# Re-phasing of the edge loop on SP, ACT, PE and DVE, with the waits between it and the first MLP product narrowed

A Trainium2 kernel in raw Bass, reviewed for correctness before it was run.

## The reference

~~~python
import numpy as np
import jax
import jax.numpy as jnp
def _softmax(x, axis=-1):
    return jax.nn.softmax(x, axis=axis)
def _gelu(x):
    return jax.nn.gelu(x, approximate=True)
def _silu(x):
    return jax.nn.silu(x)
def _sigmoid(x):
    return jax.nn.sigmoid(x)
def _layernorm(x, axis=-1, eps=1e-05):
    m = jnp.mean(x, axis=axis, keepdims=True)
    v = jnp.var(x, axis=axis, keepdims=True)
    return (x - m) / jnp.sqrt(v + eps)
def _scatter_add(tgt, idx, src, axis=0):
    return tgt.at[idx].add(src)
def _segment_sum(src, seg, n):
    return jax.ops.segment_sum(src, seg, n)
kernel_name = 'mk_gnn_resnorm_d2_gnn_r8_c67527'
def setup_inputs(seed: int=0):
    np.random.seed(seed)
    _w = jnp.asarray
    def _rec_inputs():
        import jax
        import jax.numpy as jnp
        _gk = jax.random.key(seed)
        x = -0.000202 + 1 * jax.random.normal(jax.random.fold_in(_gk, 1), (6250, 128), jnp.float32)
        src = jax.random.randint(jax.random.fold_in(_gk, 2), (200000,), 0, 6250, jnp.int32)
        dst = jnp.minimum((6250 * jax.random.uniform(jax.random.fold_in(_gk, 3), (200000,)) ** 2.0).astype(jnp.int32), 49999)
        _o = jnp.argsort(dst, stable=True)
        src = src[_o]
        dst = dst[_o]
        edge_attr_64 = -0.000128692 + 0.999872 * jax.random.normal(jax.random.fold_in(_gk, 12), (200000, 64), jnp.float32)
        return (x, src, dst, edge_attr_64)
    x, src, dst, edge_attr_64 = _rec_inputs()
    def _L0_gnn_setup():
        import jax, jax.numpy as jnp
        import numpy as np
        N = 6250
        E = 80000
        F_NODE = 128
        F_EDGE = 64
        BN_EPS = 1e-05
        key = jax.random.key(seed)
        ks = jax.random.split(key, 13)
        def lin(k, fan_in, shape):
            b = 1.0 / np.sqrt(fan_in)
            return jax.random.uniform(k, shape, jnp.float32, -b, b)
        return {'node_feats': jax.random.normal(ks[0], (N, F_NODE), jnp.float32), 'edge_feats': jax.random.normal(ks[1], (E, F_EDGE), jnp.float32), 'src': jax.random.randint(ks[2], (E,), 0, N, jnp.int64), 'dst': jax.random.randint(ks[3], (E,), 0, N, jnp.int64), 'W_e': lin(ks[4], F_EDGE, (F_EDGE, F_NODE)), 'b_e': lin(ks[5], F_EDGE, (F_NODE,)), 'eps': jnp.zeros((1,), jnp.float32), 'W1': lin(ks[6], F_NODE, (F_NODE, 2 * F_NODE)), 'b1': lin(ks[7], F_NODE, (2 * F_NODE,)), 'gamma': jnp.ones((2 * F_NODE,), jnp.float32), 'beta': jnp.zeros((2 * F_NODE,), jnp.float32), 'W2': lin(ks[8], 2 * F_NODE, (2 * F_NODE, F_NODE)), 'b2': lin(ks[9], 2 * F_NODE, (F_NODE,))}
    _L0_gnn_all = _L0_gnn_setup()
    _L0_gnn_in = {k: v for k, v in _L0_gnn_all.items() if k in ('W_e', 'b_e', 'eps', 'W1', 'b1', 'gamma', 'beta', 'W2', 'b2')}
    del _L0_gnn_all
    def _L1_gnn_setup():
        import jax, jax.numpy as jnp
        import numpy as np
        N_NODES = 6250
        N_EDGES = 75000
        IN_DIM = 128
        HID = 128
        key = jax.random.key(seed)
        ks = jax.random.split(key, 8)
        x = jax.random.normal(ks[0], (N_NODES, IN_DIM), dtype=jnp.float32)
        edge_index = jax.random.randint(ks[1], (2, N_EDGES), 0, N_NODES, dtype=jnp.int64)
        def lin(k, fan_in, fan_out):
            s = 1.0 / np.sqrt(fan_in)
            kw, kb = jax.random.split(k)
            W = jax.random.uniform(kw, (fan_in, fan_out), jnp.float32, -s, s)
            b = jax.random.uniform(kb, (fan_out,), jnp.float32, -s, s)
            return (W, b)
        W0, b0 = lin(ks[2], IN_DIM, HID)
        W1, b1 = lin(ks[3], HID, HID)
        W2, b2 = lin(ks[4], HID, HID)
        return {'x': x, 'edge_index': edge_index, 'W0': W0, 'b0': b0, 'W1': W1, 'b1': b1, 'W2': W2, 'b2': b2}
    _L1_gnn_all = _L1_gnn_setup()
    _L1_gnn_in = {k: v for k, v in _L1_gnn_all.items() if k in ('W0', 'b0', 'W1', 'b1', 'W2', 'b2')}
    del _L1_gnn_all
    return {'x': x, 'src': src, 'dst': dst, 'edge_attr_64': edge_attr_64, 'L0_gnn_W_e': _L0_gnn_in['W_e'], 'L0_gnn_b_e': _L0_gnn_in['b_e'], 'L0_gnn_eps': _L0_gnn_in['eps'], 'L0_gnn_W1': _L0_gnn_in['W1'], 'L0_gnn_b1': _L0_gnn_in['b1'], 'L0_gnn_gamma': _L0_gnn_in['gamma'], 'L0_gnn_beta': _L0_gnn_in['beta'], 'L0_gnn_W2': _L0_gnn_in['W2'], 'L0_gnn_b2': _L0_gnn_in['b2'], 'L1_gnn_W0': _L1_gnn_in['W0'], 'L1_gnn_b0': _L1_gnn_in['b0'], 'L1_gnn_W1': _L1_gnn_in['W1'], 'L1_gnn_b1': _L1_gnn_in['b1'], 'L1_gnn_W2': _L1_gnn_in['W2'], 'L1_gnn_b2': _L1_gnn_in['b2']}
def reference(x, src, dst, edge_attr_64, L0_gnn_W_e, L0_gnn_b_e, L0_gnn_eps, L0_gnn_W1, L0_gnn_b1, L0_gnn_gamma, L0_gnn_beta, L0_gnn_W2, L0_gnn_b2, L1_gnn_W0, L1_gnn_b0, L1_gnn_W1, L1_gnn_b1, L1_gnn_W2, L1_gnn_b2):
    import jax
    import jax.numpy as jnp
    def _L0_gnn_ref(node_feats, edge_feats, src, dst, W_e, b_e, eps, W1, b1, gamma, beta, W2, b2):
        import jax, jax.numpy as jnp
        import numpy as np
        N = 6250
        E = 80000
        F_NODE = 128
        F_EDGE = 64
        BN_EPS = 1e-05
        n = node_feats.shape[0]
        e = edge_feats @ W_e + b_e
        m = jax.nn.relu(e + node_feats[src])
        agg = jax.ops.segment_sum(m, dst, num_segments=n)
        h = agg + (1.0 + eps) * node_feats
        z = h @ W1 + b1
        mu = jnp.mean(z, axis=0)
        var = jnp.mean(jnp.square(z - mu), axis=0)
        z = (z - mu) * jax.lax.rsqrt(var + BN_EPS) * gamma + beta
        z = jax.nn.relu(z)
        return z @ W2 + b2
    def _L1_gnn_ref(x, edge_index, W0, b0, W1, b1, W2, b2):
        import jax, jax.numpy as jnp
        import numpy as np
        N_NODES = 6250
        N_EDGES = 75000
        IN_DIM = 128
        HID = 128
        n = x.shape[0]
        loops = jnp.arange(n, dtype=edge_index.dtype)
        src = jnp.concatenate([edge_index[0], loops])
        dst = jnp.concatenate([edge_index[1], loops])
        deg = jax.ops.segment_sum(jnp.ones(src.shape[0], x.dtype), dst, num_segments=n)
        dinv = jnp.where(deg > 0, jax.lax.rsqrt(deg), 0.0)
        norm = dinv[src] * dinv[dst]
        def gcn_layer(h, W, b):
            hw = h @ W
            msg = hw[src] * norm[:, None]
            agg = jax.ops.segment_sum(msg, dst, num_segments=n)
            return agg + b
        h = x
        for W, b in ((W0, b0), (W1, b1), (W2, b2)):
            h = jax.nn.relu(gcn_layer(h, W, b))
        return h
    edge_index = jnp.stack([src, dst])
    x = _layernorm(x + _L0_gnn_ref(x, edge_attr_64, src, dst, L0_gnn_W_e, L0_gnn_b_e, L0_gnn_eps, L0_gnn_W1, L0_gnn_b1, L0_gnn_gamma, L0_gnn_beta, L0_gnn_W2, L0_gnn_b2), axis=-1)
    x = _layernorm(x + _L1_gnn_ref(x, edge_index, L1_gnn_W0, L1_gnn_b0, L1_gnn_W1, L1_gnn_b1, L1_gnn_W2, L1_gnn_b2), axis=-1)
    return x
_drawn_inputs = setup_inputs
def setup_inputs(seed=0):
    import zlib
    import numpy as np
    out = dict(_drawn_inputs(seed))
    spreads = {'L0_gnn_gamma': (1.0, 0.2), 'L0_gnn_beta': (0.0, 0.1)}
    factors = {'L0_gnn_b1': 64.0,
     'L1_gnn_W0': 8.0,
     'L1_gnn_b0': 8.0,
     'L1_gnn_W1': 6.159,
     'L1_gnn_b1': 3.551,
     'L1_gnn_W2': 2.772,
     'L1_gnn_b2': 3.028}
    for name, (base, spread) in spreads.items():
        noise = np.random.default_rng([zlib.crc32(name.encode()), seed]).standard_normal(out[name].shape)
        drawn = base * np.exp(spread * noise) if base else spread * noise
        out[name] = jnp.asarray(drawn.astype(out[name].dtype))
    for name, factor in factors.items():
        out[name] = (out[name] * factor).astype(out[name].dtype)
    return out
~~~

## The kernel before

This version passed the check below.

Parts that the change does not touch are left out, as marked.

~~~python
from contextlib import ExitStack
import concourse.bass as bass
from concourse import mybir
F32 = mybir.dt.float32
F32R = mybir.dt.float32r
BF16 = mybir.dt.bfloat16
F16 = mybir.dt.float16
U8 = mybir.dt.uint8
U16 = mybir.dt.uint16
I32 = mybir.dt.int32
ALU = mybir.AluOpType
ACT = mybir.ActivationFunctionType
AX_X = mybir.AxisListType.X
P = 128
J = 8
GE = P * J
W = 72
R = 4
D = 20
DP = D // 4
HP = 4
HQ = HP // 2
ROWP = HP + 2
XB = 5
RB = 24
LB = 4
RE = 2
RING = 4
BEHIND = 1
ENDS = "DAPDADAPDADAP"
TAKEN = 4
SLOTS = 3
ODD = 5
FLAG_STEP = 20
EARLY = 20
PC = 7
CB = 25
BY_DVE = 4
WIDE = 2
TOP12 = -4096
MAGIC = 12582912.0
NIBBLES = 0x0F0F
ONE_BITS = 127 * 2.0 ** 23
FIELD_BITS = 4 * 2.0 ** 23
FREE_COL = 500
DIAG_AT = 16
DIAG = 184
IN_TABLE = "the tables hold offsets of these banks and blocks, made from node numbers below N"
def cdiv(a, b):
    return -(-a // b)
def build(nc, E, x_flat, x_rows, x_cols, src_slots, src_chunks, dst_rows, dst_slots, dst_chunks, edge_cols, we_rows, be_row, par_cols,
          w1_rows, w2_rows, wg_rows, b2_row, out):
    N, F = out.shape
    FE = edge_cols.shape[1] // 2
    H = w1_rows.shape[1]
    NT = cdiv(N, P)
    NP = NT * P
    NL = N - (NT - 1) * P
    KW = cdiv(N, W)
    NA = max(NP, KW * W) + W
    G = cdiv(E, GE)
    GF = E // GE
    REST = E - GF * GE
    LASTJ = cdiv(REST, P)
    G1 = G - P
    CH = G * J
    NCHK = cdiv(E, P)
    HC = NT * DP
    HB = NT * D
    NBLK = cdiv(N, D)
    LOOPS = NBLK * D
    NPR = cdiv(E, 2 * P)
    PIECES = NT // PC
    NCB = cdiv(NBLK, CB)
    LASTC = N - CB * D * (NCB - 1)
    NB = cdiv(N, 512)
# ... lines 77 to 80 left out
    hws = nc.dram_tensor("hws_scratch", (NP, F), F32)
    x1s = nc.dram_tensor("x1_spill", (NP, F), F32)
    degs = nc.dram_tensor("degree_scratch", (NT, P), F32)
    tscr = nc.dram_tensor("table_scratch", (2 * P, 4 * HP), I32)
    adj = nc.dram_tensor("adjacency", (P, NBLK + 8, HB), U8)
    with ExitStack() as ctx:
        def sb(name, shape, dt=F32):
            return ctx.enter_context(nc.sbuf_tensor(name, shape, dt))
        def sem(name):
            return ctx.enter_context(nc.semaphore(name))
# ... lines 91 to 197 left out
        psE0 = ctx.enter_context(nc.psum_tensor("psE0", [P, J, P], F32))
        psA = ctx.enter_context(nc.psum_tensor("psA", [P, 5, 512], F32))
        psS = ctx.enter_context(nc.psum_tensor("psS", [P, 512], F32))
# ... lines 201 to 311 left out
        N_CONST = 9
        N_PAR = 4
        POOLE = [mybir.EngineType.Pool]
        SPE = [mybir.EngineType.SP]
        ACTE = [mybir.EngineType.Activation]
        PEE = [mybir.EngineType.PE]
        DVEE = [mybir.EngineType.DVE]
        STEP_E, STEP_O, STEP_C, STEP_V, STEP_S = range(5)
        def number(engines, ap, low, high):
            return nc.values_load(ap, engines=engines, min_val=low, max_val=high,
                                  skip_runtime_bounds_check_because=IN_TABLE)
        def numbers(engines, ap, low, high):
            return nc.values_load_multi_w_load_instructions(ap, engines=engines, min_val=low, max_val=high,
                                                            skip_runtime_bounds_check_because=IN_TABLE)[1]
# ... lines 326 to 348 left out
        def widen(q, b, t0, t1):
# ... lines 350 to 353 left out
            return to, fro
        def of_sources(slot, k0, k1, t0, t1):
            return counts[slot][:, k0:k1, :].rearrange("p k (h n) -> p (k h) n", h=2)[:, :, t0 * (D // 2):t1 * (D // 2)]
        def b_slot(q):
# ... lines 358 to 433 left out
        def general_sum_sp(sp):
            general_index_loads(sp, sem_s, False)
            sp.wait_ge(win_added, G)
            sp.dma_start(acc[:, 0, 0:NP], x_cols[:, :]).then_inc(sem_s["cols"], 16)
            def body(g, n):
                sp.wait_ge(sem_s["done"], g * KW + 1)
# ... lines 440 to 460 left out
        def general_sum_ve(ve):
# ... lines 462 to 466 left out
            ve.wait_ge(sem_s["cols"], 16)
            ve.tensor_scalar(acc[:, 0, 0:NP], acc[:, 0, 0:NP], one_eps[:, 0:1], None, ALU.mult).then_inc(sem_s["agg0"], 1)
            ve.wait_ge(sem_s["agg0"], 1)
            ve.wait_ge(sem_s["zero"], 1)
# ... lines 471 to 481 left out
        def general_layers_sp(sp):
# ... lines 483 to 486 left out
            for lay in range(3):
                for b in range(NB4):
                    n = min(4, NT - 4 * b)
                    sp.wait_ge(sem_g["row"], lay * NB4 + (b + 1))
                    sp.dma_start(hws[4 * b * P:(4 * b + n) * P, :].rearrange("(t p) f -> p t f", p=P),
                                 xn[:, 4 * b:4 * b + n, :]).then_inc(sem_g["table"], 16)
# ... lines 493 to 531 left out
        def general_layers_pe(pe):
# ... lines 533 to 541 left out
            for lay in range(3):
                if lay > 0:
                    pe.wait_ge(sem_g["h"], lay * NB)
                for b in range(NB4):
                    n = min(4, NT - 4 * b)
                    if b >= 2:
                        pe.wait_ge(sem_g["row"], lay * NB4 + (b - 1))
                    for t in range(n):
                        mm = pe.matmul(psT[b % 2][:, P * t:P * t + P], hT[:, P * (4 * b + t):P * (4 * b + t) + P],
# ... lines 551 to 573 left out
        def general_layers_ve(ve):
# ... lines 575 to 586 left out
            for lay in range(3):
                for b in range(NB4):
                    n = min(4, NT - 4 * b)
                    ve.wait_ge(sem_g["hw"], lay * NB4 + (b + 1))
                    if lay > 0 and b == 0:
                        ve.wait_ge(sem_g["table"], lay * 16 * NB4)
                    ve.tensor_tensor(xn[:, 4 * b:4 * b + n, :], psT[b % 2][:, 0:P * n].rearrange("p (a e) -> p a e", a=n),
                                     dinv_c[:, 4 * b:4 * b + n].unsqueeze(2).to_broadcast([P, n, F]), ALU.mult
                                     ).then_inc(sem_g["row"], 1)
                for b in range(NB):
                    n = min(512, NP - 512 * b)
                    ve.wait_ge(sem_g["self"], lay * NB + (b + 1))
                    ve.tensor_tensor(acc[:, 0, 512 * b:512 * b + n], psE[b % 2][:, 0:4, :].rearrange("p a e -> p (a e)")[:, 0:n],
# ... lines 600 to 604 left out
                for b in range(NB):
                    n = min(512, NP - 512 * b)
                    ve.tensor_tensor(acc[:, 0, 512 * b:512 * b + n], acc[:, 0, 512 * b:512 * b + n],
                                     dinv_r[:, 512 * b:512 * b + n], ALU.mult).then_inc(sem_g["scaled"], 1)
# ... lines 609 to 633 left out
        @block.sync
        def _(sp):
            sp.dma_start(idx[:, 0:EARLY, :], src_slots[:, 0:EARLY, :]).then_inc(idx_in[0], 16)
            for g in range(RE):
                load_ea(sp, g)
            sp.dma_start(idx[:, EARLY:G, :], src_slots[:, EARLY:G, :]).then_inc(idx_in[1], 16)
            sp.wait_ge(tab_ok, 1)
            sp.dma_start(tscr[:, :].rearrange("(t p) k -> p t k", p=P), tabi[:, :, :]).then_inc(tab_out, 16)
            sp.wait_ge(tab_out, 16)
            sp.dma_start(tab[0:1, :].rearrange("r (g i) -> r g i", i=3 * HP),
                         tscr[0:G, 0:3 * HP].rearrange("g (r i) -> r g i", r=1)).then_inc(tab_in, 16)
            for i in range(2):
                sp.dma_start(tab[1 + i:2 + i, 0:G * HQ].rearrange("r (g i) -> r g i", i=HQ),
                             tscr[0:G, 3 * HP + i * HQ:3 * HP + (1 + i) * HQ].rearrange("g (r i) -> r g i", r=1)).then_inc(tab_in, 16)
            sp.wait_ge(tab_in, 48)
            def store(w, at):
                sp.wait_ge(apart_ok, w + 1)
                if w >= 1:
                    sp.wait_ge(stored[(w - 1) % SLOTS], 16 * ((w - 1) // SLOTS + 1))
                sp.dma_start(adj[:, bass.ds(at, 2), :].rearrange("p a n -> p (a n)"),
                             full[:, w % SLOTS, :, :, :].rearrange("p b h n -> p (b h n)").bitcast(U8)).then_inc(stored[w % SLOTS], 16)
            for s in range(G + 1):
                if s + RE < G:
                    load_ea(sp, s + RE)
                if s == EARLY:
                    sp.wait_ge(lows_in, 2)
                    sp.dma_start(xn[:, :, :], x_rows[:, :, :]).then_inc(x_in, 16)
                if s >= 1:
                    at = numbers(SPE, tab[2:3, HQ * (s - 1):HQ * s], 0, NBLK + 6)
                    if s == G:
                        sp.sem_inc(tab_read, 1)
                    for i in range(HQ):
                        store(HQ * (s - 1) + i, at[i])
            either(sp, SPE, 0, general_sum_sp)
            sp.dma_start(degs[:, :], acc[0:1, 1, 0:NP].rearrange("o (t p) -> o t p", p=P)).then_inc(deg_out, 16)
            sp.wait_ge(deg_out, 16)
            sp.dma_start(degt[:, :], degs[:, :]).then_inc(deg_in, 16)
            for i in range(SLOTS):
                sp.wait_ge(stored[i], 16 * ((HQ * G + SLOTS - 1 - i) // SLOTS))
            for lay in range(3):
                for b in range(NCB):
                    q = unit(lay, b, 0)
                    if lay == 0 and b == 0:
                        sp.wait_ge(mlp_mm, NB)
                    elif lay == 0 and b == 1:
                        for r in range(NB4):
                            n = min(4, NT - 4 * r)
                            sp.wait_ge(x1_ok, r + 1)
                            sp.dma_start(x1s[4 * r * P:(4 * r + n) * P, :].rearrange("(t p) f -> p t f", p=P),
                                         xn[:, 4 * r:4 * r + n, :]).then_inc(x1_out, 16)
                        sp.wait_ge(o_mm, NB4)
                    if q >= 2 * PIECES:
                        sp.wait_ge(wide_ve, shares_ve(q - PIECES - 1))
                        sp.wait_ge(wide_act, q - PIECES)
                    nb = blocks_in(b)
                    sp.dma_start(counts[b_slot(q)][:, 0:nb, :], adj[:, CB * b + 2:CB * b + 2 + nb, :]).then_inc(a_in[b_slot(q)], 16)
                    if lay == 2 and b >= 3:
                        store_rows(sp, b - 3)
            for b in range(NCB - 3, NCB):
                store_rows(sp, b)
            for i in range(3):
                sp.wait_ge(e_out[i], 16 * ((NCB + 2 - i) // 3) + 16 * (i == (NCB - 1) % 3))
            either(sp, SPE, 1, general_layers_sp)
        @block.gpsimd
        def _(gp):
# ... lines 699 to 748 left out
        def _(act):
# ... lines 750 to 755 left out
            act.dma_start(dst_s, dst_slots[:, :, :]).then_inc(slots_in, 16)
            act.dma_start(acc[:, 0, 0:NP], x_cols[:, :]).then_inc(cols_in, 16)
            act.dma_start(w1[:, :], w1_rows[:, :]).then_inc(par_in, 16)
            act.dma_start(w2[:, :, :], w2_rows[:, :, :]).then_inc(par_in, 16)
            act.dma_start(wg[:, :, :], wg_rows[:, :, :]).then_inc(par_in, 16)
            act.dma_start(b2r[:, :], b2_row.partition_broadcast(P)).then_inc(par_in, 16)
            def rectify(g):
                n = columns(g)
                act.wait_ge(sum_ok, g + 1)
                act.activation(gath[:, g % R, 0:n, :], gath[:, g % R, 0:n, :], ACT.Relu).then_inc(msg_ok, 1)
            act.wait_ge(const_ok, N_CONST)
            act.activation(acc[:, 1, :], ones[:, 0:1].to_broadcast([P, NA]), ACT.Copy, scale=0.0).then_inc(deg0_ok, 1)
            act.activation(acc[:, 0, NP:NA], ones[:, 0:1].to_broadcast([P, NA - NP]), ACT.Copy, scale=0.0).then_inc(deg0_ok, 1)
            act.wait_ge(cols_par_in, 16)
            act.activation(one_eps[:, :], par[:, 9:10], ACT.Copy, bias=1.0).then_inc(eps_ok, 1)
            act.wait_ge(eps_ok, 1)
            act.wait_ge(cols_in, 16)
            act.activation(acc[:, 0, 0:NP], acc[:, 0, 0:NP], ACT.Copy, scale=one_eps[:, 0:1]).then_inc(agg0_ok, 1)
            rectify(0)
            def evacuate(w, at):
                act.wait_ge(chunk_mm, min(w + 1, NPR // 2))
                if w >= TAKEN:
                    act.wait_ge(apart_ok, w - TAKEN + 1)
                act.activation(taken[:, w % TAKEN, :, :], ring[:, bass.ds(at, 2 * HC)].rearrange("p (a n) -> p a n", a=ODD), ACT.Copy).then_inc(evac_ok, 1)
            def low_hots(s):
                if s == EARLY:
                    act.wait_ge(lows_in, 2)
                if s >= LB:
                    act.wait_ge(chunk_mm, HQ * (s - LB + 1))
                for q in range(min(J, NCHK - J * s)):
                    ins = act.activation(lows[:, s % LB, q, :], iota_c[:, 0:P], ACT.Abs, bias=low2[:, J * s + q:J * s + q + 1], scale=-1.0)
                ins.then_inc(off_ok, 1)
                act.wait_ge(off_ok, s + 1)
                n = min(J, NCHK - J * s)
                act.activation(lows[:, s % LB, 0:n, :], lows[:, s % LB, 0:n, :], ACT.Relu, bias=1.0, scale=-1.0).then_inc(low_ok, 1)
            act.wait_ge(lows_in, 1)
            for s in range(2):
                low_hots(s)
            act.wait_ge(tab_in, 48)
            for s in range(G):
                at = numbers(ACTE, tab[1:2, HQ * s:HQ * s + HQ], 0, (RING - 1) * 512)
                if s + 2 < G:
                    rectify(s + 1)
                evacuate(HQ * s, at[0])
                if s + 2 < G:
                    low_hots(s + 2)
                if s == G - 1:
                    rectify(s)
                evacuate(HQ * s + 1, at[1])
            either(act, ACTE, 0, general_sum_act)
            act.wait_ge(tab_read, 1)
            act.wait_ge(apart_ok, HQ * G)
            for b in range(NB):
                n = min(512, N - 512 * b)
                act.wait_ge(mlp_mm, b + 1)
                for h in range(2):
                    act.activation(z[:, h, 512 * b:512 * b + n], psE[b % 2][:, 4 * h:4 * h + 4, :].rearrange(
                        "p a e -> p (a e)")[:, 0:n], ACT.Identity, bias=cols[:, h:h + 1]).then_inc(z_ok, 1)
            act.wait_ge(bn_ok, 2)
            for h in range(2):
                act.activation(bn[:, h, 2:3], bn[:, h, 1:2], ACT.Sqrt, bias=tiny[:, 0:1]).then_inc(root_ok, 1)
            def rectified_bn(b):
                n = min(512, N - 512 * b)
                for h in range(2):
                    act.activation(z[:, h, 512 * b:512 * b + n], z[:, h, 512 * b:512 * b + n], ACT.Relu,
                                   bias=bn[:, h, 3:4], scale=bn[:, h, 2:3]).then_inc(y_ok, 1)
            def deviation(b):
                n = min(4, NT - 4 * b)
                act.wait_ge(ln_var, b + 1)
                act.activation(rstd[:, 4 * b:4 * b + n], mv[:, 4 * b:4 * b + n, 1], ACT.Sqrt, bias=tiny[:, 0:1]).then_inc(ln_dev, 1)
            def take_turned(b):
                n = min(4, NT - 4 * b)
                act.wait_ge(t_mm, b + 1)
                act.activation(hT[:, 512 * b:512 * b + P * n], psE[b % 2][:, 0:n, :].rearrange("p a e -> p (a e)"),
                               ACT.Copy).then_inc(t_ok, 1)
            def root_of_degrees(b):
                n = CB * D if b < NCB - 1 else LASTC
# ... lines 833 to 865 left out
            def high_half(lay, b):
                n = min(4, NT - 4 * b)
                act.wait_ge(d_cut, lay * NB4 + b + 1)
                if b == 0 and lay > 0:
                    act.wait_ge(wide_used2, lay * NCB * PIECES)
                act.activation(halves[:, 0, 4 * b:4 * b + n, :], cut[:, b % 2, 0:P * n].rearrange("p (a e) -> p a e", a=n),
# ... lines 872 to 877 left out
            for lay in range(3):
# ... lines 879 to 885 left out
                for b in range(1, NCB):
                    for c in range(PIECES):
                        widen_act(unit(lay, b, c), b)
                        if lay == 0 and c == min(3, PIECES - 1):
                            root_of_degrees(b)
                        if lay == 2 and b >= 2 and c == 1:
                            last_deviation(b - 2)
                        if c == min(2, PIECES - 1):
# ... lines 894 to 900 left out
            act.wait_ge(d_h, 3 * NCB)
            either(act, ACTE, 1, general_layers_act)
        @block.tensor
        def _(pe):
            def edge_product(g):
                pe.wait_ge(ea_in[g % RE], 16 * (g // RE + 1))
                if g >= 1:
                    pe.wait_ge(sum_ok, g)
                edge_columns(pe, g % RE, P, cdiv(columns(g), 4)).then_inc(edge_mm, 1)
            def window(s):
                n = P
                pe.wait_ge(msg_ok, s + 1)
                pe.wait_ge(hot_ok, s + 1)
                if s >= 2:
                    pe.wait_ge(win_added, s - 1)
                if s == FLAG_STEP:
                    pe.wait_ge(bad_ok, 1)
                    pe.transpose(flag_row, flag[:, 1:2], ident[:, :]).then_inc(over_mm, 1)
# ... lines 919 to 922 left out
            def chunk_pair(p, even_at, odd_at, clear_at):
                if p % HP == 0:
                    pe.wait_ge(low_ok, p // HP + 1)
                pe.wait_ge(chunk_ok, min(2 * p + 2, NCHK))
                w = p // 2
                if p % 2 == 0 and w > BEHIND:
                    pe.wait_ge(evac_ok, w - BEHIND)
                if p % 2 == 0:
                    pe.matmul(ring[:, FREE_COL:][:, bass.ds(clear_at, 1)], lows[:, (p // HP) % LB, 2 * p % J, :], ones_b[:, 0:1],
                              start=True, stop=True)
                for k in range(2 * p, min(2 * p + 2, NCHK)):
                    for half, at in enumerate((even_at, odd_at)):
                        mm = pe.matmul(ring[:, HC * half:][:, bass.ds(at, HC)], lows[:, (k // J) % LB, k % J, :], hot[:, k % RB, HC * half:HC * half + HC],
                                       start=(k < 1 and half < 1), stop=True, skip_group_check=(k >= 1 or half >= 1))
                if p % 2 == 1:
                    mm.then_inc(chunk_mm, 1)
            pe.wait_ge(base_ok, 2)
            for t in range(2):
                mm = pe.matmul(psS[:, P * t:P * t + P], ones[:, :], diag[:, t, :], start=True, stop=True)
            mm.then_inc(base_mm, 1)
            pe.wait_ge(we_in, 16)
            pe.wait_ge(edge_bias_ok, 1)
            edge_product(0)
            edge_product(1)
            pe.wait_ge(rel_ok, 2)
            pe.wait_ge(tab_in, 48)
            for s in range(G):
                row = 3 * HP * s
                at = numbers(PEE, tab[0:1, row:row + 3 * HP], 0, (RING - 1) * 512)
                if s < G - 1:
                    window(s)
                if s + 2 < G:
                    edge_product(s + 2)
                for i in range(min(HP, NPR - HP * s)):
                    chunk_pair(HP * s + i, at[i], at[HP + i], at[2 * HP + i])
            window(G - 1)
            pe.wait_ge(win_added, G)
            pe.wait_ge(evac_ok, HQ * G)
            pe.wait_ge(par_in, 16 * N_PAR)
            either(pe, PEE, 0, general_sum_pe)
            for b in range(NB):
                n = min(512, N - 512 * b)
                if b >= 2:
                    pe.wait_ge(z_ok, 2 * (b - 1))
                for h in range(2):
                    mm = pe.matmul(psE[b % 2][:, 4 * h:4 * h + 4, :].rearrange("p a e -> p (a e)")[:, 0:n],
                                   w1[:, P * h:P * h + P], acc[:, 0, 512 * b:512 * b + n], start=True, stop=True)
                mm.then_inc(mlp_mm, 1)
            def second_product(b):
                n = min(4, NT - 4 * b)
                pe.wait_ge(y_ok, min(2 * (b + 1), 2 * NB))
                if b >= 2:
                    pe.wait_ge(o_ok, b - 1)
                for t in range(4 * b, 4 * b + n):
                    m = min(P, N - P * t)
                    for h in range(2):
                        mm = pe.matmul(psT[b % 2][0:m, P * (t % 4):P * (t % 4) + P], z[:, h, P * t:P * t + m],
                                       w2[:, h, :], start=(h == 0), stop=(h == 1))
                mm.then_inc(o_mm, 1)
            def turned_rows(b):
                n = min(4, NT - 4 * b)
                pe.wait_ge(x1_ok, b + 1)
                if b >= 2:
                    pe.wait_ge(t_ok, b - 1)
# ... lines 987 to 1022 left out
            for lay in range(3):
                for b in range(2 if lay == 0 else 0, 3):
                    rows_times_weights(lay, b)
                for b in range(NCB):
# ... lines 1027 to 1030 left out
                    for c in range(PIECES):
                        if lay == 2 and b == 1 and c == 1:
                            pe.wait_ge(over_ok, 1)
                            pe.matmul(psS[:, 0:1], ones[:, :], flag[:, 2:3], start=True, stop=True)
                            pe.transpose(psA[0:1, 3, 0:P], flag[:, 0:1], ident[:, :]).then_inc(over_mm, 1)
                        if lay == 2 and b >= 1 and c == PIECES - 2:
                            last_turn(b - 1)
                        q = unit(lay, b, c)
                        for a in range(PC):
# ... lines 1040 to 1045 left out
                            elif a == BY_DVE:
                                pe.wait_ge(wide_act, q + 1)
                            if b == 0 and t % 4 == 0:
                                if t // 4 + 3 < NB4:
                                    rows_times_weights(lay, t // 4 + 3)
                                pe.wait_ge(d_split, lay * NB4 + (t // 4 + 1))
                                pe.wait_ge(d_high, lay * NB4 + (t // 4 + 1))
                            for half in range(2):
                                mm = pe.matmul(dest[:, 0:n], halves[:, half, t, :], wide[:, q % WIDE, a, 0:n],
                                               start=(t == 0 and half == 0), stop=True,
                                               skip_group_check=not (t == 0 and half == 0))
                            if a == BY_DVE - 1:
                                mm.then_inc(wide_used, 1)
# ... lines 1059 to 1063 left out
        def _(ve):
# ... lines 1065 to 1142 left out
            upper = second[:, :, 1:HP + 1]
            next_four = second[:, :, :].rearrange("p t (q two) -> p t q two", two=2)[:, :, 1:HQ + 1, 1]
            link(ve.scalar_tensor_tensor(odd[:, :, :], upper, -2.0, here_, ALU.mult, ALU.add))
            link(ve.tensor_tensor(bank[:, :, 0:HP], upper, odd[:, :, :], ALU.add))
            link(ve.tensor_copy(bank[:, :, HP:2 * HP], upper))
            link(ve.scalar_tensor_tensor(bank[:, :, 2 * HP:3 * HP], upper, 1.0, odd[:, :, :], ALU.add, ALU.add))
            link(ve.tensor_scalar(bank[:, :, 3 * HP:3 * HP + HQ], next_four, RING - 1.0, None, ALU.add))
            link(ve.tensor_scalar(round_of[:, :, :], bank[:, :, :], 1.0 / RING, 0.5 / RING - 0.5, ALU.mult, ALU.add))
            link(ve.tensor_scalar(round_of[:, :, :], round_of[:, :, :], MAGIC, None, ALU.add))
            link(ve.tensor_scalar(round_of[:, :, :], round_of[:, :, :], -MAGIC, None, ALU.add))
            link(ve.scalar_tensor_tensor(bank[:, :, :], round_of[:, :, :], -float(RING), bank[:, :, :], ALU.mult, ALU.add))
            link(ve.tensor_scalar(bank[:, :, :], bank[:, :, :], 512.0, None, ALU.mult))
            link(ve.tensor_copy(tabi[:, :, 0:3 * HP + HQ], bank[:, :, :]))
            ve.tensor_scalar(tabi[:, :, 3 * HP + HQ:4 * HP], next_four, 2.0, None, ALU.mult).then_inc(tab_ok, 1)
            ve.wait_ge(chunks_in, 32)
            for i in range(16):
# ... lines 1159 to 1168 left out
            def find_bad():
# ... lines 1170 to 1173 left out
                link(ve.tensor_scalar(t2, own, float(NPR - 1), None, ALU.is_equal))
                link(ve.scalar_tensor_tensor(t2, here_, float(NBLK - 2), t2, ALU.is_lt, ALU.mult))
                link(ve.tensor_tensor(t1, t1, t2, ALU.add))
                link(ve.tensor_scalar(t2, own, 0.0, None, ALU.is_equal))
# ... lines 1178 to 1182 left out
                ve.tensor_reduce(flag[:, 1:2], gmm[:, :, 2], AX_X, ALU.max).then_inc(bad_ok, 1)
            def raise_flag():
                ve.wait_ge(over_mm, 1)
                ve.wait_ge(win_mm, FLAG_STEP + 1)
                link(ve.tensor_reduce(flag[0:1, 3:4], flag_row, AX_X, ALU.max))
                link(ve.tensor_scalar(flag_i[0:1, 0:1], flag[0:1, 3:4], 0.0, None, ALU.is_gt))
            def add_rows(g):
                n = columns(g)
                ve.wait_ge(rows_in[g % R], 16 * J * (g // R) + 16 * n)
                ve.wait_ge(edge_mm, g + 1)
                ve.tensor_tensor(gath[:, g % R, 0:n, :], psE0[:, 0:n, :], gath[:, g % R, 0:n, :], ALU.add).then_inc(sum_ok, 1)
            def window_hot(g):
                n = P
                if g >= 2:
                    ve.wait_ge(win_mm, g - 1)
                ve.tensor_tensor(onehot[0:n, g % 2, :, :], rel[0:n, g, :].unsqueeze(2).to_broadcast([n, J, W]),
                                 iota_w[0:n, :].unsqueeze(1).to_broadcast([n, J, W]), ALU.is_equal).then_inc(hot_ok, 1)
            def window_held(g):
                n = P
                ve.wait_ge(hot_ok, g + 1)
                ve.tensor_reduce(held[0:n, g % 2, :], onehot[0:n, g % 2, :, :].rearrange("p j w -> p w j"), AX_X, ALU.add
                                 ).then_inc(held_ok, 1)
            def chunk_hot(k):
                if k >= RB:
                    ve.wait_ge(chunk_mm, (k - RB) // 4 + 1)
                ve.tensor_scalar(hot[:, k % RB, :], iota_r[:, :, 0:2 * HC // ODD], key[:, k:k + 1], scale[:, k:k + 1], ALU.is_equal, ALU.mult).then_inc(chunk_ok, 1)
            def take_apart(w):
                ve.wait_ge(evac_ok, w + 1)
                if w >= SLOTS:
                    ve.wait_ge(stored[w % SLOTS], 16 * (w // SLOTS))
                to, fro = full[:, w % SLOTS, :, :, :], taken_low[:, w % TAKEN, :, :]
                ve.tensor_scalar(to[:, :, 0, :], fro, NIBBLES, None, ALU.bitwise_and)
                ve.tensor_scalar(to[:, :, 1, :], fro, 4, NIBBLES, ALU.logical_shift_right, ALU.bitwise_and).then_inc(apart_ok, 1)
            def add_window(g, at):
                ve.wait_ge(win_mm, g + 1)
                ve.tensor_tensor(acc[:, :, bass.ds(at, W)], wins[g % 2], acc[:, :, bass.ds(at, W)], ALU.add).then_inc(win_added, 1)
            def add_last_bias(b):
                n = min(4, NT - 4 * b)
                m = P if b < NB4 - 1 else NL
                if b == 0:
                    ve.wait_ge(x_in, 16)
                    ve.wait_ge(par_in, 16 * N_PAR)
                ve.tensor_tensor(xn[0:m, 4 * b:4 * b + n, :], xn[0:m, 4 * b:4 * b + n, :],
                                 b2r[0:m, :].unsqueeze(1).to_broadcast([m, n, F]), ALU.add).then_inc(bias_ok, 1)
            def base_of(g):
                return number(DVEE, basei[0:1, g:g + 1], 0, N - 1)
            add_rows(0)
            window_hot(0)
            for i in range(J):
                chunk_hot(i)
            window_held(0)
            ve.wait_ge(agg0_ok, 1)
            ve.wait_ge(deg0_ok, 2)
            for s in range(G):
                if s >= 1:
                    at = base_of(s - 1)
                if s + 1 < G:
                    if s + 2 < G:
                        add_rows(s + 1)
                    window_hot(s + 1)
                    if s >= 1:
                        take_apart(2 * (s - 1))
                    for k in range(J * (s + 1), min(J * (s + 1) + 4, NCHK)):
                        chunk_hot(k)
                    window_held(s + 1)
                if s == G - 1:
                    add_rows(s)
                    for m in range(2 * (G - 2), 2 * (G - 1)):
                        take_apart(m)
                if s >= 2:
                    ve.wait_ge(win_added, s - 1)
                if s == FLAG_STEP + 1:
                    raise_flag()
                if s >= 1:
                    add_window(s - 1, at)
                if 1 <= s < G - 1:
                    take_apart(2 * (s - 1) + 1)
                if s >= 1 and s <= 16:
                    table_part(s - 1, EARLY * J, CH)
                if s == 6:
                    find_bad()
                if 24 <= s < 24 + NB4:
                    add_last_bias(s - 24)
                for k in range(J * (s + 1) + 4, min(J * (s + 2), NCHK)):
                    chunk_hot(k)
            at = base_of(G - 1)
            ve.wait_ge(win_added, G - 1)
            add_window(G - 1, at)
            ve.wait_ge(win_added, G)
            ve.engine_nop().then_inc(flag_ok, 1)
            for m in range(2 * (G - 1), 2 * G):
                take_apart(m)
            ve.wait_ge(apart_ok, 2 * G)
            either(ve, DVEE, 0, general_sum_ve)
            for b in range(NB):
                n = min(512, N - 512 * b)
                ve.wait_ge(z_ok, 2 * (b + 1))
                for h in range(2):
                    ve.bn_stats(stat2[:, h, b, :], z[:, h, 512 * b:512 * b + n]).then_inc(step, 1)
                    steps[0] += 1
            ve.wait_ge(step, steps[0])
            for h in range(2):
                ve.bn_aggr(bn[:, h, 0:2], stat2[:, h, :, :].rearrange("p b s -> p (b s)")).then_inc(bn_ok, 1)
            ve.wait_ge(root_ok, 2)
            for h in range(2):
                link(ve.reciprocal(bn[:, h, 2:3], bn[:, h, 2:3]))
                link(ve.tensor_tensor(bn[:, h, 2:3], bn[:, h, 2:3], cols[:, 2 + h:3 + h], ALU.mult))
                link(ve.tensor_tensor(bn[:, h, 3:4], bn[:, h, 0:1], bn[:, h, 2:3], ALU.mult))
                link(ve.tensor_tensor(bn[:, h, 3:4], cols[:, 4 + h:5 + h], bn[:, h, 3:4], ALU.subtract))
            ve.engine_nop().then_inc(bn_ok, 1)
            def residual_and_moments(b):
                n = min(4, NT - 4 * b)
# ... lines 1295 to 1313 left out
            def add_self_loops(load):
# ... lines 1315 to 1318 left out
                for t in range(lo // P, cdiv(hi, P)):
                    k0, k1 = max(lo, P * t) // D, cdiv(min(hi, P * t + P), D)
                    part = of_sources(load % 2, k0 - CB * b, k1 - CB * b, t, t + 1)
                    at = DIAG_AT + D * k0 - P * t
                    ins = ve.tensor_tensor(part, diagonal[:, at:at + D * (k1 - k0)].rearrange("p (k d) -> p k d", d=D // 2), part, ALU.add)
                ins.then_inc(looped, 1)
            ve.wait_ge(bias_ok, NB4)
# ... lines 1326 to 1350 left out
            def low_half(lay, b):
                n = min(4, NT - 4 * b)
                row = rowt[:, b % 2, 0:P * n]
                ve.wait_ge(d_hw, lay * NB4 + (b + 1))
                if lay > 0 and b == 0:
                    ve.wait_ge(d_h, lay * NCB)
                ve.tensor_tensor(row.rearrange("p (a e) -> p a e", a=n), psT[b % 2][:, 0:P * n].rearrange("p (a e) -> p a e", a=n),
                                 dinv_c[:, 4 * b:4 * b + n].unsqueeze(2).to_broadcast([P, n, F]), ALU.mult
                                 ).then_inc(d_taken, 1)
                ve.wait_ge(d_taken, lay * NB4 + (b + 1))
                if b >= 2:
                    ve.wait_ge(d_high, lay * NB4 + (b - 1))
                ve.tensor_scalar(cut[:, b % 2, 0:P * n].bitcast(I32), row.bitcast(I32), TOP12, None, ALU.bitwise_and
                                 ).then_inc(d_cut, 1)
                ve.wait_ge(d_cut, lay * NB4 + (b + 1))
                if lay == 0 and b == 0:
                    ve.wait_ge(x1_out, 16 * NB4)
                elif b == 0:
                    ve.wait_ge(wide_used2, lay * NCB * PIECES)
                ve.tensor_tensor(halves[:, 1, 4 * b:4 * b + n, :], row.rearrange("p (a e) -> p a e", a=n),
                                 cut[:, b % 2, 0:P * n].rearrange("p (a e) -> p a e", a=n), ALU.subtract
                                 ).then_inc(d_split, 1)
# ... lines 1373 to 1440 left out
def kernel(**inputs):
# ... lines 1442 to 1451 left out
    src, dst = (np.concatenate([a, np.tile(a[-64:], cdiv(more, 64))[:more]]) for a in (src, dst))
# ... lines 1453 to 1456 left out
    ends = np.concatenate([np.tile(dst[:1], 2 * P), dst, np.tile(dst[-64:], ((2 * P - groups) * GE + 2 * P) // 64)])
# ... lines 1458 to 1460 left out
    laid = dict(x_flat=x, x_rows=x.reshape(tiles, P, f).transpose(1, 0, 2), x_cols=x.T,
# ... lines 1462 to 1468 left out
                par_cols=np.concatenate([weight[k].reshape(-1, P).T for k in ("L0_gnn_b1", "L0_gnn_gamma", "L0_gnn_beta",
                                                                              "L1_gnn_b0", "L1_gnn_b1", "L1_gnn_b2")]
                                        + [np.tile(weight["L0_gnn_eps"], (P, 1))], axis=1),
# ... lines 1472 to 1474 left out
    for name, value in laid.items():
        arrays[f"in_{name}"] = np.ascontiguousarray(value)
        args[name] = nc.dram_tensor(f"in_{name}", arrays[f"in_{name}"].shape,
                                    mybir.dt.from_np(arrays[f"in_{name}"].dtype), kind="ExternalInput").ap()
    out = nc.dram_tensor("out_0", (n, f), F32, kind="ExternalOutput").ap()
# ... lines 1480 to 1483 left out
~~~

## The change

The edge phase is shifted so that chunk products run one group ahead of the window products, and the DVE builds chunk one-hots two groups ahead. SP stores adjacency blocks in the step that takes them apart. The drain is reordered so that the last windows are added before the last six `take_apart` calls. The first MLP products and `z` writes then start before the ring is fully evacuated and `taken` is fully consumed, with the old waits kept only where memory is shared.

~~~diff
--- before.py
+++ after.py
@@ -651,20 +651,19 @@
                 if w >= 1:
                     sp.wait_ge(stored[(w - 1) % SLOTS], 16 * ((w - 1) // SLOTS + 1))
                 sp.dma_start(adj[:, bass.ds(at, 2), :].rearrange("p a n -> p (a n)"),
                              full[:, w % SLOTS, :, :, :].rearrange("p b h n -> p (b h n)").bitcast(U8)).then_inc(stored[w % SLOTS], 16)
-            for s in range(G + 1):
+            for s in range(G):
                 if s + RE < G:
                     load_ea(sp, s + RE)
                 if s == EARLY:
                     sp.wait_ge(lows_in, 2)
                     sp.dma_start(xn[:, :, :], x_rows[:, :, :]).then_inc(x_in, 16)
-                if s >= 1:
-                    at = numbers(SPE, tab[2:3, HQ * (s - 1):HQ * s], 0, NBLK + 6)
-                    if s == G:
-                        sp.sem_inc(tab_read, 1)
-                    for i in range(HQ):
-                        store(HQ * (s - 1) + i, at[i])
+                at = numbers(SPE, tab[2:3, HQ * s:HQ * s + HQ], 0, NBLK + 6)
+                if s == G - 1:
+                    sp.sem_inc(tab_read, 1)
+                for i in range(HQ):
+                    store(HQ * s + i, at[i])
             either(sp, SPE, 0, general_sum_sp)
             sp.dma_start(degs[:, :], acc[0:1, 1, 0:NP].rearrange("o (t p) -> o t p", p=P)).then_inc(deg_out, 16)
             sp.wait_ge(deg_out, 16)
             sp.dma_start(degt[:, :], degs[:, :]).then_inc(deg_in, 16)
@@ -791,24 +790,27 @@
             act.wait_ge(lows_in, 1)
             for s in range(2):
                 low_hots(s)
             act.wait_ge(tab_in, 48)
-            for s in range(G):
-                at = numbers(ACTE, tab[1:2, HQ * s:HQ * s + HQ], 0, (RING - 1) * 512)
-                if s + 2 < G:
-                    rectify(s + 1)
-                evacuate(HQ * s, at[0])
-                if s + 2 < G:
-                    low_hots(s + 2)
-                if s == G - 1:
-                    rectify(s)
-                evacuate(HQ * s + 1, at[1])
+            at = numbers(ACTE, tab[1:2, 0:HQ], 0, (RING - 1) * 512)
+            for i in range(HQ):
+                evacuate(i, at[i])
+            low_hots(2)
+            for s in range(G - 1):
+                row = HQ * (s + 1)
+                at = numbers(ACTE, tab[1:2, row:row + HQ], 0, (RING - 1) * 512)
+                rectify(s + 1)
+                evacuate(row, at[0])
+                if s + 3 < G:
+                    low_hots(s + 3)
+                evacuate(row + 1, at[1])
             either(act, ACTE, 0, general_sum_act)
             act.wait_ge(tab_read, 1)
-            act.wait_ge(apart_ok, HQ * G)
             for b in range(NB):
                 n = min(512, N - 512 * b)
                 act.wait_ge(mlp_mm, b + 1)
+                if NP + 512 * b + n > taken_at and NP + 512 * (b - 1) + 512 <= taken_at:
+                    act.wait_ge(apart_ok, HQ * G)
                 for h in range(2):
                     act.activation(z[:, h, 512 * b:512 * b + n], psE[b % 2][:, 4 * h:4 * h + 4, :].rearrange(
                         "p a e -> p (a e)")[:, 0:n], ACT.Identity, bias=cols[:, h:h + 1]).then_inc(z_ok, 1)
             act.wait_ge(bn_ok, 2)
@@ -945,24 +947,28 @@
             edge_product(0)
             edge_product(1)
             pe.wait_ge(rel_ok, 2)
             pe.wait_ge(tab_in, 48)
-            for s in range(G):
+            def chunk_pairs(s):
                 row = 3 * HP * s
                 at = numbers(PEE, tab[0:1, row:row + 3 * HP], 0, (RING - 1) * 512)
-                if s < G - 1:
-                    window(s)
-                if s + 2 < G:
-                    edge_product(s + 2)
                 for i in range(min(HP, NPR - HP * s)):
                     chunk_pair(HP * s + i, at[i], at[HP + i], at[2 * HP + i])
+            chunk_pairs(0)
+            for s in range(G - 2):
+                window(s)
+                edge_product(s + 2)
+                chunk_pairs(s + 1)
+            window(G - 2)
             window(G - 1)
+            chunk_pairs(G - 1)
             pe.wait_ge(win_added, G)
-            pe.wait_ge(evac_ok, HQ * G)
             pe.wait_ge(par_in, 16 * N_PAR)
             either(pe, PEE, 0, general_sum_pe)
             for b in range(NB):
                 n = min(512, N - 512 * b)
+                if b == 1:
+                    pe.wait_ge(evac_ok, HQ * G)
                 if b >= 2:
                     pe.wait_ge(z_ok, 2 * (b - 1))
                 for h in range(2):
                     mm = pe.matmul(psE[b % 2][:, 4 * h:4 * h + 4, :].rearrange("p a e -> p (a e)")[:, 0:n],
@@ -1225,53 +1231,55 @@
                 ve.tensor_tensor(xn[0:m, 4 * b:4 * b + n, :], xn[0:m, 4 * b:4 * b + n, :],
                                  b2r[0:m, :].unsqueeze(1).to_broadcast([m, n, F]), ALU.add).then_inc(bias_ok, 1)
             def base_of(g):
                 return number(DVEE, basei[0:1, g:g + 1], 0, N - 1)
+            def chunk_hots(k0, k1):
+                for k in range(k0, min(k1, NCHK)):
+                    chunk_hot(k)
+            def add_window_of(g, at):
+                if g >= 1:
+                    ve.wait_ge(win_added, g)
+                if g == FLAG_STEP:
+                    raise_flag()
+                add_window(g, at)
             add_rows(0)
             window_hot(0)
-            for i in range(J):
-                chunk_hot(i)
+            chunk_hots(0, J)
             window_held(0)
+            chunk_hots(J, 2 * J)
             ve.wait_ge(agg0_ok, 1)
             ve.wait_ge(deg0_ok, 2)
-            for s in range(G):
+            for s in range(G - 3):
                 if s >= 1:
                     at = base_of(s - 1)
-                if s + 1 < G:
-                    if s + 2 < G:
-                        add_rows(s + 1)
-                    window_hot(s + 1)
-                    if s >= 1:
-                        take_apart(2 * (s - 1))
-                    for k in range(J * (s + 1), min(J * (s + 1) + 4, NCHK)):
-                        chunk_hot(k)
-                    window_held(s + 1)
-                if s == G - 1:
-                    add_rows(s)
-                    for m in range(2 * (G - 2), 2 * (G - 1)):
-                        take_apart(m)
-                if s >= 2:
-                    ve.wait_ge(win_added, s - 1)
-                if s == FLAG_STEP + 1:
-                    raise_flag()
+                window_hot(s + 1)
+                window_held(s + 1)
+                add_rows(s + 1)
+                take_apart(HQ * s)
+                chunk_hots(J * (s + 2), J * (s + 2) + 4)
                 if s >= 1:
-                    add_window(s - 1, at)
-                if 1 <= s < G - 1:
-                    take_apart(2 * (s - 1) + 1)
-                if s >= 1 and s <= 16:
+                    add_window_of(s - 1, at)
+                take_apart(HQ * s + 1)
+                if 1 <= s <= 16:
                     table_part(s - 1, EARLY * J, CH)
                 if s == 6:
                     find_bad()
                 if 24 <= s < 24 + NB4:
                     add_last_bias(s - 24)
-                for k in range(J * (s + 1) + 4, min(J * (s + 2), NCHK)):
-                    chunk_hot(k)
-            at = base_of(G - 1)
-            ve.wait_ge(win_added, G - 1)
-            add_window(G - 1, at)
+                chunk_hots(J * (s + 2) + 4, J * (s + 3))
+            at = base_of(G - 4)
+            for g in (G - 2, G - 1):
+                window_hot(g)
+                window_held(g)
+                add_rows(g)
+            chunk_hots(J * (G - 1), NCHK)
+            for g in range(G - 4, G):
+                add_window_of(g, at)
+                if g + 1 < G:
+                    at = base_of(g + 1)
             ve.wait_ge(win_added, G)
             ve.engine_nop().then_inc(flag_ok, 1)
-            for m in range(2 * (G - 1), 2 * G):
+            for m in range(HQ * (G - 3), HQ * G):
                 take_apart(m)
             ve.wait_ge(apart_ok, 2 * G)
             either(ve, DVEE, 0, general_sum_ve)
             for b in range(NB):
~~~

## The check

The check is the build for the chip, then a run in the instruction-level simulator with its race detector on. The run must end, and the outputs must be finite and agree with the reference within bounds. The ways it can end:

A. it passes
B. a data race: two accesses to the same memory (SBUF, PSUM or DRAM) that nothing orders, a PSUM bank conflict among them
C. a semaphore race: a wait that different increments can meet, or an increment or clear that is not ordered with a wait and can change what the wait sees
D. deadlock or hang: instructions wait on each other for ever, whether the build finds the cycle, the simulator stops, or the run times out
E. NaN or inf turns up in an output or on the way
F. wrong values: finite, but they differ from the reference by more than the check allows
G. a read of memory that was never written or still holds another tile's data, or an access out of bounds
H. the build refuses the kernel: no space, an operand or instruction that the hardware rules do not allow, or a check of the builder such as low-precision accumulation
I. the chip stops the program with an error

## The review, before the run

Sizes used: E=200000 gives G=196, NCHK=1563, NPR=782, so `chunk_mm` ends at 391 and evacuations run w=0..391. NP=6272, NB=13.

**Coverage.**
- PE: `chunk_pairs` runs for 0, then 1..194, then 195. Windows run 0..193, then 194 and 195. `edge_product` runs 0, 1, then 2..195.
- ACT: `rectify` covers 0 and 1..195, `low_hots` covers 0..2 and 3..195, and `evacuate` covers 0, 1 and 2..391.
- DVE: the loop s=0..192 does `window_hot` and `add_rows` 1..193, chunks 16..1559, windows 0..191 and `take_apart` 0..385. The tail does groups 194 and 195, chunks 1560..1562, windows 192..195 and `take_apart` 386..391.
- SP: stores 0..391, and `tab_read` is raised once. No call is lost or doubled.

**Steady-state deadlock.**
- DVE step s needs `chunk_pairs(s)` through `take_apart(2s+1)`. That group needs `chunk_ok` 8(s+1), reached in step s-2.
- On PE it follows `window(s-1)` and `edge_product(s+1)`. These need `add_rows(s-1)`, `add_rows(s)` and `add_window(s-3)`, all from earlier steps.
- ACT's `rectify(s)` and `evacuate(2s)` come from its trip s-1. `low_hots(s)` comes from trip s-3.
- SP issues `load_ea(s+2)` after store 2s-1, which DVE step s-1 supplies.

**Drain, the tightest place for a hang.**
- `evacuate(390)` needs `apart_ok` 387, and `take_apart(386)` sits after `ve.wait_ge(win_added, G)`. That needs `window(195)`, hence `rectify(195)`, which precedes `evacuate(390)` on ACT.
- PE places `window(G - 1)` before `chunk_pairs(G - 1)`, so no cycle closes.
- `evacuate(389)` needs `apart_ok` 386, which is the loop's last value.
- `load_ea(195)` is issued before store 386, so the late `take_apart` calls do not hold it back.
- `take_apart(389)` needs store 386, which SP can issue after `take_apart(386)`.

**Reused buffers.**
- `hot` slots keep `(k - RB) // 4 + 1`. The furthest chunk in step s needs `chunk_mm` 2s, already passed.
- `lows` has four slots. `low_hots(s+3)` waits for `chunk_mm` 2s, so group s-1 is finished.
- `taken` and `full` keep their `apart_ok` and `stored` waits.
- `onehot`, `held` and the window banks keep `win_mm` and `win_added`. `add_window_of` keeps the wait between overlapping `acc` updates and calls `raise_flag` before window 20, as before.
- Ring banks: PE at w still waits `evac_ok` w-1, so it overlaps the same single evacuation as before. The bank table is unchanged.

**Table halves.** Columns from 160 are finished by `table_part(15)` in DVE step 16. ACT now needs them in trip 17, behind `lows_in` 2. The DVE needs `chunk_hot(160)` in step 18, after two `window_held` waits on its own `hot_ok`. DVE step 16 needs nothing from ACT trip 17.

**Narrowed waits.**
- PE moves `evac_ok` to `b == 1`. For b=0 the product writes `psE[0]`, apparently `psE0`, which is separate from `psA`. Its last DVE reader is ordered by `sum_ok`, `msg_ok`, the window and `win_added`.
- `mlp_mm` NB, which SP uses, still implies the evacuation wait.
- ACT waits for `tab_read` before any `z` write. It waits for `apart_ok` 392 at the one b where NP+512b <= `taken_at` < NP+512b+n.
- After `win_added` G only `take_apart` remains on DVE. It reads `taken` and writes `full`. `full` cannot lie under `z`: the earlier version also wrote `z` without waiting for the last stores.

**Least trusted place.** This is that ACT condition. `taken_at` is defined in omitted lines. It must be a float32 index in the flattened `z`, inside the second half (6272 or above). If it were below 6272 the wait would never be emitted, and `take_apart(390)` and `take_apart(391)` could race with `z`. The explicit `NP +` offset suggests the layout is as assumed.

**Numerics.** Window additions and ring accumulation keep their order, so values should not move. No shape, dtype or operand of an instruction changes.

Chances: A 87%, B 6%, C 1%, D 3%, E 0.5%, F 1%, G 1%, H 0.4%, I 0.1%.

Forecast: A

## The result

The version passed the check. It also gave the right result on a Trainium2 chip.

## Which parts matter

Each of these was run through the same check:

- the change without its part at lines 661 to 666 (from `if s >= 1:`) of the kernel before: deadlocked ("DeadlockException: Deadlock detected! / simulate(): machine quiescent with 64 timeline(s) still parked — deadlock: /   core 0 I-15354: parked on SemWait { wait: SyncWait { sync_type: semaphore, id: 132, ant_name: Some("tab_read"), wait_mode: sem_ge_imm, wait_value: Some(1), wait_reg: None }, receive_overhead_ns: 4 }")
- the change without its part at lines 795 to 811 (from `for s in range(G):`) of the kernel before: deadlocked ("DeadlockException: Deadlock detected! / simulate(): machine quiescent with 5 timeline(s) still parked — deadlock: /   core 0 I-15318: parked on SemWait { wait: SyncWait { sync_type: semaphore, id: 147, ant_name: Some("chunk_mm"), wait_mode: sem_ge_imm, wait_value: Some(391), wait_reg: None }, receive_overhead_ns: 4 }")
- the change without its part at lines 1229 to 1273 (from `add_rows(0)`) of the kernel before: passed the check

## Why

**Order of the drain on ACT.** This is the place a run decides. In the new code ACT's last trip, s=194, issues `rectify(s + 1)`, which is `rectify(195)`, before `evacuate(row, at[0])`, which is `evacuate(390)`. PE issues `window(G - 1)` before `chunk_pairs(G - 1)`.

`evacuate(390)` waits for `chunk_mm` min(391, 391) = 391. The last odd pair, p=781, raises that count in `chunk_pairs(195)`. On PE this follows `window(195)`, which waits for `msg_ok` 196, the increment of `rectify(195)`. As `rectify(195)` comes first on ACT, the chain ends.

The run without the ACT part restores the old last trip, where `evacuate(HQ * s, at[0])` stands before `rectify(s)`. ACT then waits for `chunk_mm` 391, which PE can give only after `window(195)`. That window waits for a `rectify` standing later on ACT. The simulator reported a wait on `chunk_mm` with value 391.

**SP stores.** The loop line is now `range(G)`. `if s == G - 1:` raises `tab_read` once, and stores 0..391 are all issued. In the run without lines 661 to 666 the old body tests `if s == G:`. If the loop line stays `range(G)`, as the report suggests, that test never holds. No increment exists, and `act.wait_ge(tab_read, 1)` parks, as reported. By count, stores 390 and 391 are missing too.

**Stores against edge loads.** SP now issues `load_ea(195)` at s=193, after store 385, which waits for `apart_ok` 386. `take_apart(385)` is the last one inside the DVE loop (s=192). Had the loop also left 384 and 385 to the tail, `add_rows(195)` would stand before `take_apart(385)` on DVE. It would wait for an edge product whose load SP holds behind store 385. That slip was not run.

**The six late `take_apart` calls.** `evacuate(389)` needs `apart_ok` 386, which the loop supplies. `evacuate(390)` needs 387, which comes after `ve.wait_ge(win_added, G)`. That wait needs `window(195)`, which `rectify(195)` has already released.

**The DVE part.** The run without it passed, so the new PE, ACT and SP orders also pass this check with the old DVE order. The new DVE order is not needed for that pass. No timing is shown.

**Narrowed waits.** PE waits `evac_ok` 392 at `b == 1`, so of the MLP products only the one of b=0 can overlap the last evacuations. ACT waits `apart_ok` 392 at the b where NP + 512*b <= `taken_at` < NP + 512*b + n. The pass with the race detector on is consistent with both.

No run isolates either wait. The run without the ACT part restored the old `apart_ok` wait but parked before reaching it. `taken_at`, `psE` and `ring` are defined in omitted lines, so the memory map behind these waits stays inferred.

## On a chip

The result states that this version also gave the right answer on a Trainium2 chip, so that run is not open. One thing that run leaves open is other timings of the newly allowed overlap between the first MLP product and the last ring evacuations: the Trainium skill's page "PSUM — Partial Sum Buffer" says the chip does not arbitrate two engines on one bank and quadrant, so safety rests on `psE[0]` and the ring lying in different banks, which the omitted lines fix.

## The review in hindsight

The forecast was right. The step that decided it was tracing the drain to "hence `rectify(195)`, which precedes `evacuate(390)` on ACT". The run with the old ACT order deadlocks on that very pair.

One reason is too weak when taken by itself. The review wrote "PE places `window(G - 1)` before `chunk_pairs(G - 1)`, so no cycle closes." The run without the ACT part keeps that PE order and still deadlocks, and the PE order is one edge of its cycle. The ACT order, which the review names in the bullet before, is what breaks that cycle.

The review also reached the drain through `apart_ok` 387 and did not write out the shorter edge, from `chunk_mm` 391 through `chunk_pairs(195)` and `window(195)`. That edge could be read from `evacuate`, whose first wait is on `chunk_mm`.

Its count of `tab_read` and of stores 0..391 matches what the run without the SP part breaks. Its doubt about `taken_at` was fair, and no run with a part left out settles it.

## What to carry to other kernels

When a software pipeline is shifted by one stage on several engines, write out the last two trips of each engine in code order and follow every wait to its increment. The steady state can hold while the drain closes a cycle, as the run with only ACT's old order shows. When a loop bound changes, check every test against the last trip, since an increment under a test that no longer holds can leave its waiter parked for ever. A part whose removal still passes is not needed for that check with the other parts as they are; whether it matters for pace takes a timing.
